# A change to a kernel

A Trainium2 kernel in raw Bass. Each change is traced through the code before it is run; then its result is given, and at the end why.

## The inputs

From the reference program:

~~~python
kernel_name = 'mk_vit_tower_d4_tok_img256_r4_57e772'
~~~

The reference program's inputs, by name, type and shape:

~~~text
x: float32 [128, 64, 64, 3]
L0_tok_input_grid: float32 [64, 64, 2]
L0_tok_P_w: float32 [5, 32]
L0_tok_P_b: float32 [32]
L0_tok_spec_wr: float32 [4, 32, 32, 16, 16]
L0_tok_spec_wi: float32 [4, 32, 32, 16, 16]
L0_tok_conv_w: float32 [4, 32, 32, 3, 3]
L0_tok_conv_b: float32 [4, 32]
L0_tok_Q1_w: float32 [32, 32]
L0_tok_Q1_b: float32 [32]
L0_tok_Q2_w: float32 [32, 1]
L0_tok_Q2_b: float32 [1]
L0_attn_Wq: float32 [64, 64]
L0_attn_bq: float32 [64]
L0_attn_Wk: float32 [64, 64]
L0_attn_bk: float32 [64]
L0_attn_Wv: float32 [64, 64]
L0_attn_bv: float32 [64]
L0_attn_Wl: float32 [64, 64]
L0_attn_bl: float32 [64]
L0_attn_gamma: float32 [64]
L0_attn_beta: float32 [64]
L0_ffn_ln1_w: float32 [64]
L0_ffn_ln2_w: float32 [64]
L0_ffn_wq: float32 [64, 64]
L0_ffn_wk: float32 [32, 64]
L0_ffn_wv: float32 [32, 64]
L0_ffn_wo: float32 [64, 64]
L0_ffn_router_w: float32 [8, 64]
L0_ffn_w1: float32 [8, 170, 64]
L0_ffn_w2: float32 [8, 64, 170]
L0_ffn_w3: float32 [8, 170, 64]
L1_attn_ln1_g: float32 [64]
L1_attn_ln1_b: float32 [64]
L1_attn_qkv_w: float32 [64, 192]
L1_attn_qkv_b: float32 [192]
L1_attn_bias_table: float32 [1023]
L1_attn_scale: float32 []
L1_attn_proj_w: float32 [64, 64]
L1_attn_proj_b: float32 [64]
L1_attn_ln2_g: float32 [64]
L1_attn_ln2_b: float32 [64]
L1_ffn_W1: float32 [64, 256]
L1_ffn_b1: float32 [256]
L1_ffn_Wg: float32 [256, 8]
L1_ffn_bg: float32 [8]
L1_ffn_Wd: float32 [8, 256, 64]
L1_ffn_bd: float32 [8, 64]
L2_attn_ln1_g: float32 [64]
L2_attn_ln1_b: float32 [64]
L2_attn_Wx: float32 [64, 256]
L2_attn_bx: float32 [256]
L2_attn_Wq: float32 [32, 4]
L2_attn_Wk: float32 [32, 4]
L2_attn_Wv: float32 [32, 32]
L2_attn_Wo: float32 [256, 64]
L2_attn_bo: float32 [64]
L2_attn_ln2_g: float32 [64]
L2_attn_ln2_b: float32 [64]
L2_attn_W1: float32 [64, 256]
L2_attn_b1: float32 [256]
L2_attn_W2: float32 [256, 64]
L2_attn_b2: float32 [64]
L2_ffn_sW1: float32 [64, 64]
L2_ffn_sb1: float32 [64]
L2_ffn_sW2: float32 [64, 128]
L2_ffn_sb2: float32 [128]
L2_ffn_sW3: float32 [128, 64]
L2_ffn_sb3: float32 [64]
L2_ffn_eW1: float32 [4, 64, 128]
L2_ffn_eb1: float32 [4, 128]
L2_ffn_eW2: float32 [4, 128, 64]
L2_ffn_eb2: float32 [4, 64]
L2_ffn_eW3: float32 [4, 64, 64]
L2_ffn_eb3: float32 [4, 64]
L2_ffn_gW: float32 [64, 4]
L2_ffn_gb: float32 [4]
L3_attn_Wq: float32 [64, 512]
L3_attn_Wk: float32 [64, 512]
L3_attn_Wv: float32 [64, 512]
L3_attn_Wo: float32 [512, 64]
L3_ffn_Wg: float32 [64, 8]
L3_ffn_bg: float32 [8]
L3_ffn_W1: float32 [8, 64, 128]
L3_ffn_b1: float32 [8, 128]
L3_ffn_W2: float32 [8, 128, 64]
L3_ffn_b2: float32 [8, 64]
~~~

## The kernel

This version passes the check below. Parts that the changes do not touch are left out, as marked.

~~~python
import numpy as np
import concourse.bass as bass
from concourse import mybir
from contextlib import ExitStack
F32 = mybir.dt.float32
ACT = mybir.ActivationFunctionType
ALU = mybir.AluOpType
AX = mybir.AxisListType
IMGS, ROWS, COLS, WID, LAYERS = 128, 64, 64, 32, 4
MX, MY = 16, 16
J = ROWS // 2
PIX = J * COLS
MODES = 2 * MX * MY
CH = 512
PAIRS = IMGS // 2
XT = IMGS * 6 // 128
ET = 2 + XT
# ... lines 18 to 22 left out
def tokenizer_constants():
# ... lines 24 to 26 left out
    fwd = np.zeros((4, 32, 4, 4, 2, 2, 8, 8))
    inv = np.zeros((8, 8, 2, 4, 2, 16, 32))
    for k, (px, py) in enumerate(cls):
# ... lines 30 to 33 left out
        fwd[:, :, :, k, :, 0], fwd[:, :, :, k, :, 1] = np.cos(ang), -np.sin(ang)
        c = np.where(ky == 0, 1.0, 2.0)[:, None, None, None] / (ROWS * COLS)
        row = 2 * np.arange(16)[None, :] + s[:, None]
        ang = 2 * np.pi * (kx[:, None, None, None, None] * row[:, :, None] / ROWS
                           + ky[:, None, None, None] * w / COLS)
        inv[:, :, 0, k], inv[:, :, 1, k] = c * np.cos(ang), -c * np.sin(ang)
    sign = np.where(np.arange(128) // 32 % 2 == 0, 1.0, -1.0).reshape(128, 1)
    return (np.ascontiguousarray(fwd.reshape(128, 4, 4, 2, 128), np.float32),
            np.ascontiguousarray(inv.reshape(128, 4, 2, CH), np.float32),
            np.ascontiguousarray(sign, np.float32), np.eye(128, dtype=np.float32))
def build_tokenizer(nc, x_pairs, grid_rows, embed_w, embed_b, spec_uv, conv_w, conv_b, q1_w, q1_b, q2_w, q2_b,
                    fwd_dram, inv_dram, sign_dram, eye_dram, tok, h_dram, g_dram, m_dram):
    with ExitStack() as ctx:
        sb = lambda n, s: ctx.enter_context(nc.sbuf_tensor(n, s, F32))
        pb = lambda n, k: ctx.enter_context(nc.psum_tensor(n, [128, k, CH], F32))
        sem = lambda n: ctx.enter_context(nc.semaphore(n))
        PADDED = PIX + 2 * COLS
        spectra = sb("spectra", [128, IMGS * 128])
        g_img = spectra[:].rearrange("p (n m) -> p n m", n=IMGS)
        rows_flat = sb("rows_in", [128, 2 * PADDED])
# ... lines 54 to 60 stand in the diff
        inverse = work[:, 0:2048].rearrange("p (y g h x) -> p y g h x", y=2, g=4, h=2)
        spectral = work[:, 2048:4096]
        plane_of = [spectra[:, 2304 * t:2304 * t + 2304] if t < 7 else work[:, 0:2304] for t in range(ET)]
        planes = [ap[:, 0:PLANE] for ap in plane_of]
        inner = [ap[:, PITCH + 1:PITCH + 1 + J * PITCH].rearrange("p (j w) -> p j w", w=PITCH)[:, :, 0:COLS]
# ... lines 66 to 74 stand in the diff
        eye = sb("eye", [128, 128])
        sign = sb("sign", [128, 1])
        expand_bd = sb("expand_bd", [128, 64])
        embed_t = sb("embed_t", [128, 32])
        x_conv = sb("x_conv", [128, 64])
        conv_bd = sb("conv_bd", [128, 3, 64])
        conv_t = sb("conv_taps", [128, 3, 3, WID])
        conv_bias = sb("conv_bias", [128, 1])
        q1_t = sb("q1_taps", [128, 32])
        q1_bias = sb("q1_bias", [128, 1])
# ... lines 85 to 95 stand in the diff
        grid_pad = scratch("grid_pad", (2, 3, PLANE))
        x_slots = scratch("x_slots", (IMGS, 4, 3, RUN))
# ... lines 98 to 104 stand in the diff
        expand_in = sem("expansion_loaded")
        late_in = sem("late_constants_loaded")
        zeroed = sem("tiles_zeroed")
        pads_zeroed = sem("pads_zeroed")
        conv_in = sem("conv_weights_loaded")
        q_ready = sem("q_bias_scaled")
        basis_in = sem("basis_loaded")
        tile_in = [sem(f"tile_loaded{t}") for t in range(ET)]
# ... lines 113 to 124 left out
        z_done = sem("z_done")
# ... lines 126 to 128 left out
        a_copied = sem("inverse_copied")
        l1_done = sem("inverse_summed")
        h_new = sem("h_new")
        flip_done = sem("flip_done")
        turned_copied = sem("turned_copied")
        rows_folded = sem("rows_folded")
        cols_folded = sem("cols_folded")
        fwd_done = sem("fwd_done")
        g_ready = sem("g_ready")
        h_stored = [sem(f"h_stored{u}") for u in range(2)]
        g_stored = [sem(f"g_stored{u}") for u in range(2)]
        q1_done = sem("q1_done")
        q1_scaled = sem("q1_scaled")
        q1_leaky = sem("q1_leaky")
# ... lines 143 to 157 stand in the diff
                eng.wait_ge(signal, value)
        def pe_need(pe, signal, value):
            if not (isinstance(value, int) and value <= 0):
                pe.wait_ge(signal, value)
                pe.nop(nofuse=True)
        def sp_need(sp, signal, value):
            need(sp, signal, value)
            sp.wait_ge(zeroed, NZERO)
        def looped(eng, start, end):
            return nc.Fori(start, end, engines=bass.OrderedEngineSet([eng.engine]),
                           hint_back_edge=eng.engine == mybir.EngineType.PE)
        def over_layer(eng, body):
            body(0)
            with looped(eng, 1, NP - 1) as i:
                body(i)
            body(NP - 1)
        def over_head(eng, body):
            body(0)
            body(1)
            with looped(eng, 2, NP - 1) as i:
# ... lines 178 to 182 left out
        XSTORES = 16 * (ET // 2)
        x_tiles = x_pairs.rearrange("n (a p) x -> p (n a) x", a=2)
        def sp_embed_loads(sp):
            for t in range(2):
                sp.wait_ge(zeroed, 2 * t + 2)
                sp.dma_start(inner[t][0:2, :, :],
                             grid_rows[2 * t:2 * t + 2, :].rearrange("p (j w) -> p j w", w=COLS)).then_inc(tile_in[t], 16)
            sp.dma_start(eye[:], eye_dram).then_inc(basis_in, 16)
            for t in range(2, ET):
                sp.wait_ge(zeroed, 3 + t)
                sp.dma_start(inner[t], x_tiles[t - 2, :, :].rearrange("p (j w) -> p j w", w=COLS)).then_inc(tile_in[t], 16)
                if t == 2:
                    sp.dma_start(fwd[:], fwd_dram).then_inc(basis_in, 16)
        def sp_store_plane(sp, t):
            sp.wait_ge(tile_in[t], 16)
            sp.wait_ge(zeroed, NZERO)
# ... lines 199 to 202 left out
        def sp_store_spectrum(sp, t):
            sp.wait_ge(g_ready, t + 1)
            sp.wait_ge(zeroed, NZERO)
            if t < 2:
                sp.dma_start(grid_spec[3 * t:3 * t + 3, :, :].rearrange("p r m -> p (r m)"),
                             modes_out[t % 2][0:3, :]).then_inc(g_stored[t % 2], 16)
            else:
                sp.dma_start(x_spec[:, t - 2, :, :].rearrange("g r m -> g (r m)"), modes_out[t % 2][:])\
                    .then_inc(g_stored[t % 2], 16)
        def sp_slot(sp, slot):
            start, rows = ROW_START[slot], ROW_SET[slot]
            sp.wait_ge(pad_stored, 16 * ET)
# ... lines 215 to 218 left out
        def sp_expansion(sp):
            for ri in range(2):
                for s in range(2):
                    cols = slice(32 * ri, 32 * ri + 32)
                    at = 6 * s + ri
                    sp.dma_start(expand_bd[at:at + 5:2, cols], embed_w[2:5, :]).then_inc(expand_in, 16)
                    sp.dma_start(expand_bd[at + 12:at + 15:2, cols], embed_w[0:2, :]).then_inc(expand_in, 16)
                    sp.dma_start(expand_bd[at + 16:at + 17, cols], embed_b.rearrange("(o c) -> o c", o=1)).then_inc(expand_in, 16)
# ... lines 227 to 229 left out
        def sp_late_constants(sp, r):
            column = lambda ap: ap.rearrange("(c o) -> c o", o=1)
            part, at = slice(32 * r, 32 * r + 32), 3 * r
# ... lines 233 to 255 left out
        def sp_grid_modes(sp):
            for u in range(2):
                sp.wait_ge(g_stored[u], 16)
            for g in range(4):
                at = 32 * g + 12
# ... lines 261 to 263 left out
        def sp_embed_stores(sp):
# ... lines 265 to 268 left out
            sp.wait_ge(pad_stored, 16 * ET)
            for u in range(2):
                sp.wait_ge(g_stored[u], XSTORES)
# ... lines 272 to 274 left out
        def sp_grid_rows(sp, u):
            for dx in range(3):
                at = 32 * dx + 12
# ... lines 278 to 284 left out
        def sp_h_rows(sp, u, n):
            for h in range(2):
                at = COLS + PIX // 2 * h
                sp.dma_start(rows_in[u][:, at:at + PIX // 2].rearrange("c (p x) -> c p x", p=4),
                             h_in[bass.ds(n, 1), h, :, :, :].rearrange("n c p x -> (n c) p x")).then_inc(rows_loaded[u], 16)
        def sp_conv_weights(sp, l):
            layer = lambda dy: conv_w[bass.ds(l, 1), dy, :, :, :].rearrange("l c x o -> (l c) x o")
            for a in range(2):
                for s in range(2):
                    at = 32 * (2 * a + s)
                    for so in range(2):
                        sp.dma_start(conv_t[at:at + 32, :, so, :], layer(s - so + 1)).then_inc(conv_in, 16)
                    sp.dma_start(conv_t[at:at + 32, :, 2, :], layer(0 if s else 2)).then_inc(conv_in, 16)
            for k in range(4):
                sp.dma_start(conv_bias[32 * k:32 * k + 32, :],
                             conv_b[bass.ds(l, 1), :].rearrange("l (c o) -> (l c) o", o=1)).then_inc(conv_in, 16)
        NCONV = 16
        def sp_store_rows(sp, u, n, layers):
            sp.wait_ge(h_new, 2 * (layers + n) + 2)
            sp.wait_ge(zeroed, NZERO)
            for p in range(4):
# ... lines 306 to 353 stand in the diff
                if a >= 1:
                    sp_store_mixed(sp, l, a - 1)
                if kind == "first" and a >= 4:
                    sp_late_constants(sp, a - 4)
            if kind == "first":
                sp.wait_ge(slots_stored, 16 * 8)
                sp_grid_rows(sp, 0)
                sp_x_rows(sp, 0, 0)
            else:
                for u in range(2):
                    sp_need(sp, h_stored[u], 64 * NP * l)
                sp_need(sp, pads_zeroed, l)
# ... lines 366 to 380 stand in the diff
                    n = 2 * i + u
                    if not is_last(n):
                        sp_need(sp, a_done, 2 * (layers + n))
                        sp_load_modes(sp, 1 - u, n + 1)
                    if not is_first(n) and not is_last(n):
                        sp_need(sp, z_done, layers + n)
                        rows(sp, 1 - u, n + 1)
                    if kind == "last":
# ... lines 389 to 427 stand in the diff
            sp_embed_loads(sp)
            sp.wait_ge(zeroed, NZERO)
            for t in range(ET):
                sp_store_plane(sp, t)
            sp.dma_start(sign[:], sign_dram).then_inc(basis_in, 16)
            sp_expansion(sp)
            sp_load_weights(sp, 0, 0)
# ... lines 435 to 438 left out
            sp_mix(sp, 0, "first")
            sp_layer(sp, 0, "first")
            with sp.Fori(1, LAST) as l:
                sp_mix(sp, l, "mid")
                sp_layer(sp, l, "mid")
            sp_mix(sp, LAST, "last")
            sp_layer(sp, LAST, "last")
# ... lines 446 to 453 stand in the diff
                nc.gpsimd.memset(planes[t], 0.0).then_inc(zeroed, 1)
                pool.wait_ge(zeroed, 2 * t + 1)
                nc.gpsimd.memset(inner[t], 1.0).then_inc(zeroed, 1)
            for t in range(2, ET):
                nc.gpsimd.memset(planes[t], 0.0).then_inc(zeroed, 1)
            nc.gpsimd.memset(expand_bd[:], 0.0).then_inc(zeroed, 1)
            nc.gpsimd.memset(embed_t[:], 0.0).then_inc(zeroed, 1)
            nc.gpsimd.memset(x_conv[:], 0.0).then_inc(zeroed, 1)
            nc.gpsimd.memset(q2_bd[:], 0.0).then_inc(zeroed, 1)
# ... lines 463 to 468 stand in the diff
            if a == 0:
                pe.wait_ge(modes_loaded[u], 32 * (i + NP * l + 1))
                pe.nop(nofuse=True)
            pe_need(pe, a_copied, 2 * n + a)
            for s in range(2):
                for k in range(4):
                    for p in range(4):
                        last = nc.tensor.matmul(ab[32 * p:32 * p + 32, s, 128 * k:128 * k + 128], mode_tile[u][:, k, a, :],
                                                inv[:, k, s, 128 * p:128 * p + 128], start=True, stop=True)
            last.then_inc(a_done, 1)
        def pe_x_conv(pe, u, i, l):
            n = 2 * i + u + PAIRS * l
            pe_need(pe, z_free, 2 * n)
            pe.wait_ge(x_rows_in[u], 48 * (i + 1))
            pe.nop(nofuse=True)
            if isinstance(n, int) and n < 2:
                pe_need(pe, grid_rows_in[u], 48)
            for s in range(2):
                if s == 1:
                    pe.wait_ge(g_ready, ET + n - 1)
# ... lines 489 to 494 left out
            last.then_inc(z_done, 1)
        def pe_conv(pe, u, i, kind, l):
            n = 2 * i + u + PAIRS * l
            pe_need(pe, z_free, 2 * n)
            pe.wait_ge(rows_loaded[u], 32 * (i + NP * (l - 1) + 1))
            pe.nop(nofuse=True)
            SHIFTED = ((1, slice(0, COLS), slice(0, COLS)), (0, slice(1, COLS), slice(0, COLS - 1)),
                       (2, slice(0, COLS - 1), slice(1, COLS)))
            def moving(part, p, down, cols):
                start = COLS * (1 + down)
                return rows_in[u][part, start:start + PIX].rearrange("c (h q j w) -> c q h j w", h=2, q=4, w=COLS)[:, p, :, :, cols]
            for so in range(2):
                if so == 1 and kind != "last":
                    pe.wait_ge(g_ready, ET + n - 1)
                    pe.nop(nofuse=True)
                for dx, out, src in SHIFTED:
                    for p in range(4):
                        for a in range(2):
                            part = slice(64 * a, 64 * a + 64)
                            nc.tensor.matmul(section(zb[32 * p:32 * p + 32, 2 * a + so, :])[:, :, :, out],
                                             conv_t[part, dx, so, :], moving(part, p, 0, src), start=(dx == 1), stop=False)
            for dx, out, src in SHIFTED:
                for p in range(4):
                    for a in range(2):
                        for s in range(2):
                            part = slice(32 * (2 * a + s), 32 * (2 * a + s) + 32)
                            last = nc.tensor.matmul(section(zb[32 * p:32 * p + 32, 2 * a + 1 - s, :])[:, :, :, out],
                                                    conv_t[part, dx, 2, :], moving(part, p, -1 if s else 1, src),
                                                    start=False, stop=(dx == 2))
            last.then_inc(z_done, 1)
        def pe_flip(pe, g, q):
            pe.wait_ge(cols_folded, 2 * g + q + 1)
            pe.nop(nofuse=True)
            pe_need(pe, turned_copied, 2 * g + q)
            for x in range(2):
                for b in range(4):
                    last = nc.tensor.transpose(tb[:, x, 128 * b:128 * b + 128], folded[:, q, x, b, :], eye[:])
            last.then_inc(flip_done, 1)
        by_mode = lambda ap: ap.rearrange("p (r a y b) -> p r a y b", r=2, a=8, y=2)
        def pe_forward(pe, n, before, layers, q):
            g = n + before
            pe.wait_ge(turned_copied, 2 * g + q + 1)
            pe.nop(nofuse=True)
            if q == 0:
                pe_need(pe, z_free, 2 * (layers + n) + (2 if is_last(n) else 3))
# ... lines 540 to 551 stand in the diff
            pe.nop(nofuse=True)
            if q == 0:
                pe_need(pe, g_ready, t - 1)
            bank = zb[:, 2 + t % 2, :].rearrange("p (r x a y b) -> p r x a y b", r=2, x=2, a=8, y=2)
            for x in range(2):
                for p in range(4):
                    last = nc.tensor.matmul(bank[:, :, x, :, q, :], turned[q][:, x, p, :], fwd[:, p, 2 * x + q, tile_s(t), :],
                                            start=(q == 0 and x == 0 and p == 0), stop=(q == 1 and x == 1 and p == 3))
            last.then_inc(fwd_done, 1)
        def pe_q1(pe, u, m, r):
            if r == 0:
                pe.wait_ge(h_new, 2 * (PAIRS * LAST + m) + 2)
                pe.nop(nofuse=True)
                pe_need(pe, tok_ready, m)
            pe_need(pe, q1_leaky, 2 * m + r)
            for k in range(4):
                for p in range(2):
                    part = slice(32 * (2 * r + p), 32 * (2 * r + p) + 32)
                    last = nc.tensor.matmul(tb[32 * k:32 * k + 32, p, :], q1_t[part, :], rows_out[u][part, CH * k:CH * k + CH],
# ... lines 571 to 579 left out
        def pe_pair(pe, u, i, kind, l):
            n = 2 * i + u
            before, layers = ET + PAIRS * l, PAIRS * l
# ... lines 583 to 612 left out
        def pe_last(pe, kind, l):
            before, layers = ET + PAIRS * l, PAIRS * l
# ... lines 615 to 624 left out
        def _(pe):
# ... lines 626 to 631 left out
            def expand(i):
                if i == 0:
                    pe.wait_ge(expand_in, 16 * 15)
                    pe.wait_ge(x_modes_in, 16 * 8)
                    pe.wait_ge(g_ready, ET)
                    pe.wait_ge(turned_copied, 2 * ET)
                elif i >= 2:
                    pe.wait_ge(expand_act, i - 1)
                    pe.wait_ge(expand_dve, i - 1)
                pe.nop(nofuse=True)
                for px in range(2):
                    for g in range(4):
                        rows = slice(32 * g, 32 * g + 24)
                        last = nc.tensor.matmul(xbank[i % 2][g][64 * px:64 * px + 64, :], expand_bd[rows, :],
                                                x_modes[rows, 4 * i:4 * i + 4, 128 * px:128 * px + 128], start=True, stop=True)
                last.then_inc(expanded, 1)
            def mix(l, first):
                if first:
                    for i in range(8):
                        expand(i)
                    pe.wait_ge(expand_act, 8)
                    pe.wait_ge(expand_dve, 8)
                else:
                    pe_need(pe, z_free, 2 * PAIRS * l)
# ... lines 656 to 673 stand in the diff
                pe.nop(nofuse=True)
                pe.wait_ge(mixed_dve, 8 * (l + 1))
                pe.nop(nofuse=True)
                pe.wait_ge(conv_in, 64 + 16 * NCONV * l)
                pe.nop(nofuse=True)
            pe.wait_ge(basis_in, 32)
            for t in range(ET + 1):
                if t >= 1:
                    pe_tile_forward(pe, t - 1, 0)
                    pe_flip(pe, t - 1, 1)
                    pe_tile_forward(pe, t - 1, 1)
                if t < ET:
                    pe_flip(pe, t, 0)
            mix(0, True)
            mix_out(0)
            pe.wait_ge(late_in, 16 * NLATE)
            pe.nop(nofuse=True)
            for dx in range(3):
                last = nc.tensor.matmul(ab[32 * dx:32 * dx + 32, 0, 0:64], embed_t[:], conv_bd[:, dx, :],
                                        start=True, stop=True)
            last.then_inc(x_conv_done, 1)
            pe_need(pe, x_conv_ready, 1)
            run("first", 0)
            with pe.Fori(1, LAST) as l:
# ... lines 698 to 700 left out
            mix(LAST, False)
            mix_out(LAST)
            run("last", LAST)
        @block.scalar
        def _(act):
# ... lines 706 to 721 stand in the diff
                nc.scalar.activation(by_row[:, r, :].rearrange("p (b n) -> p b n", b=2), tb[:], ACT.Identity,
# ... lines 723 to 731 stand in the diff
                def next_inverse(a):
                    if not is_last(n):
                        inverse_copy(n + 1 + layers, a)
                if is_first(n):
                    inverse_copy(n + layers, 0)
                    inverse_copy(n + layers, 1)
                if kind == "last":
                    if not (isinstance(n, int) and n < 2):
# ... lines 740 to 747 left out
                g = n - 1 + ET + layers
# ... lines 749 to 756 left out
            def run(kind, l):
# ... lines 758 to 761 left out
                if kind != "last":
                    for q in range(2):
                        turned_copy(PAIRS - 1 + ET + PAIRS * l, q)
                    modes_copy(1, PAIRS - 1, l, NP - 1)
                else:
                    tokens(0, PAIRS - 2, NP - 1)
                    scaled(PAIRS - 1, 0)
                    scaled(PAIRS - 1, 1)
                    tokens(1, PAIRS - 1, NP - 1)
            def mix(l, first):
                if first:
                    for i in range(8):
                        act.wait_ge(expanded, i + 1)
                        for g in range(2):
                            at = 128 * (32 * g + 4 * i)
                            last = nc.scalar.activation(spectra[:, at:at + CH], xbank[i % 2][g], ACT.Identity)
# ... lines 778 to 786 stand in the diff
                    act.wait_ge(x_conv_done, 1)
                    nc.scalar.activation(x_conv[0:96, :], ab[0:96, 0, 0:64], ACT.Identity).then_inc(x_conv_ready, 1)
                run(kind, l)
            for t in range(ET):
                for q in range(2):
# ... lines 792 to 798 stand in the diff
            act.wait_ge(q_ready, 1)
            layer(LAST, "last")
        @block.vector
        def _(dve):
            def inverse_sums(n, a):
                dve.wait_ge(a_copied, 2 * n + a + 1)
                need(dve, spec_ready, 2 * n)
                up, low = (inv_copy[a][:, :, 256 * x:256 * x + 256].rearrange("p s (y m) -> p s y m", y=2) for x in range(2))
# ... lines 807 to 809 left out
            def spectral_rows(n):
                dve.wait_ge(l1_done, 2 * n + 2)
                need(dve, z_free, 2 * n)
                base, delta = (inverse[:, y, :, :, :].rearrange("p g h (j w) -> p (g h j) w", w=COLS // 2) for y in range(2))
                halves = spectral.rearrange("p (r v w) -> p r v w", v=2, w=COLS // 2)
                nc.vector.tensor_tensor(halves[:, :, 0, :], base, delta, ALU.add).then_inc(spec_ready, 1)
                nc.vector.tensor_tensor(halves[:, :, 1, :], base, delta, ALU.subtract).then_inc(spec_ready, 1)
            def new_rows(u, n, kind, l, i):
                g = n + PAIRS * l
                need(dve, h_stored[u], 64 * (NP * l + i) if kind != "last" else 64 * NP * LAST)
                if kind != "last":
                    dve.wait_ge(rows_folded, ET + g - 1)
# ... lines 822 to 824 left out
                dve.wait_ge(z_done, g + 1)
# ... lines 826 to 840 left out
            def fold_cols(g):
                dve.wait_ge(rows_folded, g + 1)
                v = by_row[:].rearrange("p x (j v w) -> p (x j) v w", v=2, w=COLS // 2)
                for y, op in ((0, ALU.add), (1, ALU.subtract)):
                    need(dve, flip_done, 2 * g + y - 1)
                    nc.vector.tensor_tensor(folded[:, y, :, :, :].rearrange("p x b (j w) -> p (x b j) w", w=COLS // 2),
                                            v[:, :, 0, :], v[:, :, 1, :], op).then_inc(cols_folded, 1)
            def fold_tile(t):
                dve.wait_ge(tile_in[t], 16)
                dve.wait_ge(zeroed, ET + 2)
# ... lines 851 to 853 left out
            def fold_pair(u, n, layers):
                dve.wait_ge(h_new, 2 * (layers + n) + 2)
# ... lines 856 to 858 left out
            def pair(u, i, kind, l):
                n, layers = 2 * i + u, PAIRS * l
# ... lines 861 to 863 left out
                if is_first(n):
                    inverse_sums(n + layers, 0)
                    inverse_sums(n + layers, 1)
                    spectral_rows(n + layers)
                new_rows(u, n, kind, l, i)
                next_inverse(0)
                if kind == "last":
# ... lines 871 to 873 left out
                    if not is_last(n):
                        spectral_rows(n + 1 + layers)
# ... lines 876 to 878 left out
                fold_pair(u, n, layers)
                next_inverse(1)
                fold_cols(ET + layers + n)
                if not is_last(n):
                    spectral_rows(n + 1 + layers)
            def head(m, r):
# ... lines 885 to 891 stand in the diff
                def body(i):
                    for u in range(2):
                        pair(u, i, kind, l)
                (over_head if kind == "last" else over_layer)(dve, body)
# ... lines 896 to 901 stand in the diff
                        dve.wait_ge(expanded, i + 1)
                        for g in range(2, 4):
                            at = 128 * (32 * g + 4 * i)
                            last = nc.vector.tensor_copy(spectra[:, at:at + CH], xbank[i % 2][g])
                        last.then_inc(expand_dve, 1)
                else:
                    need(dve, z_done, PAIRS * l)
                    for u in range(2):
                        nc.vector.memset(rows_in[u][:, 0:COLS], 0.0)
                        last = nc.vector.memset(rows_in[u][:, COLS + PIX:PADDED], 0.0)
# ... lines 912 to 926 stand in the diff
            dve.wait_ge(basis_in, 48)
            mix(0, True)
            dve.wait_ge(late_in, 16 * NLATE)
            dve.wait_ge(conv_in, 64)
            nc.vector.tensor_scalar(q1_bias01[:], q1_bias[:], 0.01, None, ALU.mult).then_inc(q_ready, 1)
            run("first", 0)
            with dve.Fori(1, LAST) as l:
# ... lines 934 to 936 left out
            mix(LAST, False)
            dve.wait_ge(conv_in, 64 + 16 * NCONV * LAST)
            run("last", LAST)
# ... lines 940 to 948 left out
def block_constants():
# ... lines 950 to 957 left out
    sign = np.where(np.arange(hd) < hd // 2, -1.0, 1.0)
# ... lines 959 to 964 left out
    c["before"] = np.tile((e[None, :] < e[:, None]).astype(np.float32).reshape(1, 64), (128, 1))
# ... lines 966 to 1093 left out
def packed(parts):
    total = sum(np.asarray(v).shape[1] for v in parts.values())
    out, at, where = np.zeros((128, total), np.float32), 0, {}
# ... lines 1097 to 1163 left out
    def sem(self, stage, who):
        return self.sems[stage, who]
# ... lines 1166 to 1171 left out
    def need(self, who, step, u):
        self.eng.wait_ge(self.s.sem(self.stage, who), self.s.count(self.stage, who, step, u, self.it))
        if self.apart:
            self.eng.nop(nofuse=True)
# ... lines 1176 to 1182 left out
def build_blocks(nc, tok, out_dram, weights_dram, consts_dram, where_w, where_c):
    with ExitStack() as ctx:
        sb = lambda n, s: ctx.enter_context(nc.sbuf_tensor(n, s, F32))
        sem = lambda n: ctx.enter_context(nc.semaphore(n))
        wts = sb("weights", [128, weights_dram.shape[1]])
        cst = sb("constants", [128, consts_dram.shape[1]])
        def W(name):
            src, where = (wts, where_w) if name in where_w else (cst, where_c)
            p, at, n = where[name]
# ... lines 1192 to 1197 left out
        Q, K = per("qt", [128, BLK]), per("kt", [128, BLK])
# ... lines 1199 to 1219 left out
        eye = W("eye")
# ... lines 1221 to 1233 left out
        def moments_vector(d, tag, src, first=None):
            for u in R:
                if first:
                    first(u)
                else:
                    d.eng.wait_ge(sig.sem(d.before, "dve"), sig.count(d.before, "dve", "h", u, d.it))
# ... lines 1240 to 1257 left out
        def ln_vector(d, tag, src, dst, first=None, out=None):
# ... lines 1259 to 1324 left out
        at = lambda t: 128 * (2 * (t % 2) + t // 2)
# ... lines 1326 to 1360 left out
        def rank_vector(d, score, n, k, before, after, to=None):
# ... lines 1362 to 1855 left out
        def small_softmax(d, src, n, after, exp_step, at=96, who="pe", by_half=lambda ap: ap):
# ... lines 1857 to 1875 left out
        def small_exp(a, n, step, at=96):
# ... lines 1877 to 2536 left out
        first = where_w["l0a_beta"][1] + where_w["l0a_beta"][2]
# ... lines 2538 to 2540 left out
        def _(sp):
            sp.dma_start(cst[:], consts_dram).then_inc(loaded, 16)
            sp.dma_start(wts[:, 0:first], weights_dram[:, 0:first]).then_inc(loaded, 16)
# ... lines 2544 to 2548 left out
            sp.dma_start(wts[:, first:], weights_dram[:, first:]).then_inc(rest, 16)
# ... lines 2550 to 2639 left out
def kernel(**inputs):
# ... lines 2641 to 2650 left out
    scratch = lambda name, shape: nc.dram_tensor(name, shape, F32, kind="Internal").ap()
# ... lines 2652 to 2661 left out
~~~

## The check

Each version is built for the chip and then run in the instruction-level simulator with its race detector on. The run must end, and the outputs must be finite and agree with the reference within bounds. A version can fail by a data race, a semaphore race, a deadlock, NaN or inf, wrong values, a read of memory that it has not written, or a refusal by the build. The simulator fills memory that was never written with NaN and refuses most reads of bytes that still belong to an earlier tile. The race detector takes semaphore waits and drains, with what follows from them, as order. Queue order serves between TensorE's matmuls and transposes, except in the row-tile case below; on another engine it does not order a compute instruction's write after an earlier compute instruction's read, whatever the distance. It also counts as data races, when nothing orders them, two engines on one PSUM bank and 32-partition quadrant, reads included; two matmuls from different row tiles of one tiling mode into one bank and quadrant; and two Pool instructions in which different Q7 cores both read or both write the same 16 partitions, the cores being counted from each operand's start partition. A wait on an engine's compute instruction covers its earlier compute instructions. Most reads of SBUF or PSUM bytes last written under another tensor's name are refused, padding included.

## Change 1, to the kernel above

~~~diff
--- before.py
+++ after.py
@@ -54,7 +54,7 @@
         rows_in = [rows_flat[:, PADDED * u:PADDED * u + PADDED] for u in range(2)]
         rows_flat_out = sb("rows_out", [128, 2 * PIX + 4160])
         rows_out = [rows_flat_out[:, PIX * u:PIX * u + PIX] for u in range(2)]
-        mixed = [rows_flat_out[:, 4096 + 2048 * v:4096 + 2048 * v + 2048] for v in range(2)]
+        mixed = [rows_flat_out[:, at:at + 2048] for at in (4096, 6144, 0, 2048)]
         x_modes = rows_flat_out[:, 0:8192].rearrange("p (n m) -> p n m", m=MX * MY)
         x_rows = [ap.rearrange("p (a n) -> p a n", a=2) for ap in (rows_flat[:, 0:4160], rows_flat_out[:, 4096:8256])]
         work = sb("work", [128, 4096])
@@ -66,9 +66,11 @@
                  for ap in plane_of]
         by_row = sb("by_row", [128, 2, 1024])
         folded = sb("folded", [128, 2, 2, 4, 128])
-        inv_copy = [sb("inv_copy", [128, 2, CH])[:], spectra[:, 15360:16384].rearrange("p (s x) -> p s x", s=2)]
-        turned = [sb(f"turned{q}", [128, 2, 4, 128]) for q in range(2)]
-        modes_out = [sb(f"modes_out{u}", [128, MODES]) for u in range(2)]
+        turned_both = sb("turned", [128, 2, 2, 4, 128])
+        inv_copy = [sb(f"inv_copy{a}", [128, 2, CH]) for a in range(2)]
+        turned = [turned_both[:, q, :, :, :] for q in range(2)]
+        modes_out = [inv_copy[0][:, u, :] for u in range(2)]
+        tok_out = [spectra[:, CH * u:CH * u + CH] for u in range(2)]
         mode_tile = [sb(f"mode_tile{u}", [128, 4, 2, WID]) for u in range(2)]
         fwd = sb("fwd_basis", [128, 4, 4, 2, 128])
         inv = sb("inv_basis", [128, 4, 2, CH])
@@ -85,11 +87,13 @@
         q1_bias01 = sb("q1_bias01", [128, 1])
         q2_bd = sb("q2_bd", [128, 4])
         q2_bias = sb("q2_bias", [128, 1])
-        uv = [sb(f"uv{u}", [128, 2, MY, WID]) for u in range(2)]
+        uv_flat = [sb("uv", [128, 2048])[:], by_row[:].rearrange("p x n -> p (x n)"),
+                   folded[:].rearrange("p y x b n -> p (y x b n)"), turned_both[:].rearrange("p q x b n -> p (q x b n)")]
+        uv = [ap.rearrange("p (x r y o) -> p x r y o", x=2, r=2, y=MY) for ap in uv_flat]
         zb, ab, tb = pb("zbank", 4), pb("abank", 2), pb("tbank", 2)
         gb = zb[:, 3, :]
-        mix_lo = [zb[:, 0:2, :], ab[:, 0:2, :]]
-        mix_hi = [zb[:, 2:4, :], tb[:, 0:2, :]]
+        mix_bank = [[zb[:, y, :] for y in range(4)], [ab[:, 0, :], ab[:, 1, :], tb[:, 0, :], tb[:, 1, :]]]
+        mix_half = [[zb[:, 0:2, :], zb[:, 2:4, :]], [ab[:, 0:2, :], tb[:, 0:2, :]]]
         xbank = [[zb[:, g, :] for g in range(4)], [ab[:, 0, :], ab[:, 1, :], tb[:, 0, :], tb[:, 1, :]]]
         scratch = lambda name, shape: nc.dram_tensor(name, shape, F32, kind="Internal").ap()
         x_pad = scratch("x_pad", (IMGS, 2, 3, PLANE))
@@ -98,7 +102,6 @@
         grid_slots = scratch("grid_slots", (4, 3, RUN))
         x_spec = scratch("x_spec", (IMGS, 6, 2, MX * MY))
         grid_spec = scratch("grid_spec", (6, 2, MX * MY))
-        g_half = scratch("g_half", (2 * WID, 2, IMGS, 128))
         m_img = scratch("m_img", (IMGS, 4, 8, CH))
         h_sec = h_dram.rearrange("n a s c (p x) -> n p c (a s) x", p=4)
         h_in = h_dram.rearrange("n a s c (p h x) -> n h (a s c) p x", p=4, h=2)
@@ -143,15 +146,14 @@
         q2_done = sem("q2_done")
         tok_ready = sem("tok_ready")
         tok_stored = [sem(f"tok_stored{u}") for u in range(2)]
-        g_in = sem("spectra_loaded")
-        uv_in = [sem(f"uv_loaded{u}") for u in range(2)]
+        uv_in = [sem(f"uv_loaded{v}") for v in range(4)]
         uv_ready = sem("uv_signed")
         mix_done = sem("mix_done")
         mixed_act = sem("mixed_copied_act")
         mixed_dve = sem("mixed_copied_dve")
-        m_stored = [sem(f"m_stored{u}") for u in range(2)]
+        m_stored = [sem(f"m_stored{v}") for v in range(4)]
         NP = PAIRS // 2
-        NZERO = ET + 2 + 7
+        NZERO = ET + 2 + 8
         LAST = LAYERS - 1
         def need(eng, signal, value):
             if not (isinstance(value, int) and value <= 0):
@@ -306,48 +308,47 @@
                 sp.dma_start(h_sec[bass.ds(n, 1), p, :, :, :].rearrange("n c g x -> (n c) g x"),
                              rows_out[u][32 * p:32 * p + 32, :].rearrange("c (g x) -> c g x", g=4))\
                     .then_inc(h_stored[u], 16)
-        def sp_store_modes(sp, u, n, before):
-            sp.wait_ge(g_ready, before + n + 1)
-            sp.wait_ge(zeroed, NZERO)
-            for a in range(2):
-                sp.dma_start(g_half[:, :, bass.ds(2 * n + a, 1), :].rearrange("p r a m -> p r (a m)"),
-                             modes_out[u][64 * a:64 * a + 64, 0:256].rearrange("p (r m) -> p r m", r=2))\
-                    .then_inc(g_stored[u], 16)
         def sp_store_tokens(sp, u, n):
             sp.wait_ge(tok_ready, n + 1)
             sp.wait_ge(zeroed, NZERO)
             for k in range(4):
                 for h in range(2):
                     sp.dma_start(tok[bass.ds(2 * n + k // 2, 1), k % 2, 16 * h:16 * h + 16, :].rearrange("g (p j) w -> (g p) j w", p=4),
-                                 modes_out[u][k:k + 97:32, 256 * h:256 * h + 256].rearrange("p (j w) -> p j w", w=COLS))\
+                                 tok_out[u][k:k + 97:32, 256 * h:256 * h + 256].rearrange("p (j w) -> p j w", w=COLS))\
                         .then_inc(tok_stored[u], 16)
         def sp_load_modes(sp, u, n):
             for a in range(2):
                 sp.dma_start(mode_tile[u][:, :, a, :],
                              m_img[bass.ds(2 * n + a, 1), :, :, :].rearrange("n k b (m o) -> (n b m) k o", o=WID))\
                     .then_inc(modes_loaded[u], 16)
-        def sp_load_spectra(sp, imgs):
-            for part in range(4):
-                px, ri = part // 2, part % 2
-                sp.dma_start(g_img[32 * part:32 * part + 32, imgs, :].rearrange("p n m -> p (n m)"),
-                             g_half[32 * px:32 * px + 32, ri, imgs, :].rearrange("c n m -> c (n m)")).then_inc(g_in, 16)
-        EARLY = slice(0, 116)
-        LATE = (slice(116, 120), slice(120, IMGS))
         def sp_load_weights(sp, l, a):
-            v = a % 2
-            sp_need(sp, mix_done, 8 * l + a - 1)
+            v = a % 4
+            if a >= 4:
+                sp.wait_ge(mix_done, 8 * l + a - 3)
+                sp.wait_ge(zeroed, NZERO)
+            elif a == 0:
+                sp_need(sp, mix_done, 8 * l)
+            elif a == 1:
+                sp.wait_ge(cols_folded, 2 * (ET + PAIRS * l))
+                sp.wait_ge(zeroed, NZERO)
+            elif a == 2:
+                sp.wait_ge(flip_done, 2 * (ET + PAIRS * l))
+                sp.wait_ge(zeroed, NZERO)
+            else:
+                sp.wait_ge(fwd_done, 2 * (ET + PAIRS * l))
+                sp.wait_ge(zeroed, NZERO)
             for px in range(2):
-                sp.dma_start(uv[v][64 * px:64 * px + 64, :, :, :].rearrange("p a y o -> p (a y o)"),
+                sp.dma_start(uv[v][64 * px:64 * px + 64, px, :, :, :].rearrange("p r y o -> p (r y o)"),
                              spec_uv[bass.ds(l, 1), 8 * px + a, :, :].rearrange("l p n -> (l p) n")).then_inc(uv_in[v], 16)
         def sp_store_mixed(sp, l, a):
             sp.wait_ge(mixed_act, 8 * l + a + 1)
             sp.wait_ge(zeroed, NZERO)
             sp.wait_ge(mixed_dve, 8 * l + a + 1)
             sp.wait_ge(zeroed, NZERO)
-            sp.dma_start(m_img[:, :, a, :], mixed[a % 2].rearrange("p (k x) -> p k x", k=4)).then_inc(m_stored[a % 2], 16)
+            sp.dma_start(m_img[:, :, a, :], mixed[a % 4].rearrange("p (k x) -> p k x", k=4)).then_inc(m_stored[a % 4], 16)
         def sp_mix(sp, l, kind):
             for a in range(8):
-                if a >= 2 or (a == 1 and kind == "first"):
+                if a >= 4 or (a >= 1 and kind == "first"):
                     sp_load_weights(sp, l, a)
                 if kind == "first" and a in (1, 2, 3, 4):
                     sp_slot(sp, a - 1)
@@ -366,15 +367,15 @@
                 sp_h_rows(sp, 0, 0)
                 sp_h_rows(sp, 1, 1)
             sp_store_mixed(sp, l, 7)
-            for u in range(2):
-                sp.wait_ge(m_stored[u], 16 * 4 * (l + 1))
+            for v in range(4):
+                sp.wait_ge(m_stored[v], 16 * 2 * (l + 1))
                 sp.wait_ge(zeroed, NZERO)
             sp_load_modes(sp, 0, 0)
             if kind == "first":
                 sp_grid_rows(sp, 1)
                 sp_x_rows(sp, 1, 1)
         def sp_layer(sp, l, kind):
-            before, layers = ET + PAIRS * l, PAIRS * l
+            layers = PAIRS * l
             rows = sp_x_rows if kind == "first" else sp_h_rows
             def body(i):
                 for u in range(2):
@@ -389,39 +390,20 @@
                         if not (isinstance(n, int) and n < 3):
                             sp_store_tokens(sp, 1 - u, n - 3)
                         continue
-                    if not (isinstance(n, int) and n < 2):
-                        sp_store_modes(sp, u, n - 2, before)
                     if not is_first(n):
                         sp_store_rows(sp, 1 - u, n - 1, layers)
-                    if isinstance(n, int) and n == PAIRS - 2 and kind != "first":
-                        for w in range(2):
-                            sp.wait_ge(g_stored[w], XSTORES + 32 * (NP * l + 29))
-                            sp.wait_ge(zeroed, NZERO)
-                        sp_load_spectra(sp, EARLY)
+                    if isinstance(n, int) and n == PAIRS - 2:
                         sp_load_weights(sp, l + 1, 0)
-                        sp_load_weights(sp, l + 1, 1)
             (over_head if kind == "last" else over_layer)(sp, body)
             if kind == "last":
                 for n in range(PAIRS - 3, PAIRS):
                     sp_store_tokens(sp, n % 2, n)
                 return
-            if kind == "first":
-                sp_need(sp, z_done, PAIRS)
-                sp_load_spectra(sp, EARLY)
-                sp_load_weights(sp, l + 1, 0)
-                sp_load_weights(sp, l + 1, 1)
-            sp_store_modes(sp, 0, PAIRS - 2, before)
-            for w in range(2):
-                sp.wait_ge(g_stored[w], XSTORES + 32 * (NP * l + 31))
-                sp.wait_ge(zeroed, NZERO)
-            sp_load_spectra(sp, LATE[0])
             sp_store_rows(sp, 1, PAIRS - 1, layers)
             sp_conv_weights(sp, l + 1)
-            sp_store_modes(sp, 1, PAIRS - 1, before)
-            for w in range(2):
-                sp.wait_ge(g_stored[w], XSTORES + 32 * NP * (l + 1))
-                sp.wait_ge(zeroed, NZERO)
-            sp_load_spectra(sp, LATE[1])
+            for a in range(1, 4):
+                sp_load_weights(sp, l + 1, a)
+        mixed_of = lambda a, py: mixed[a % 4].rearrange("p (x b y n) -> p b y x n", x=2, b=2, y=8)[:, py, :, :, :]
         block = ctx.enter_context(nc.Block())
         @block.sync
         def _(sp):
@@ -446,8 +428,9 @@
             for u in range(2):
                 sp.wait_ge(tok_stored[u], 128 * NP)
                 sp.wait_ge(h_stored[u], 64 * NP * LAST)
-                sp.wait_ge(g_stored[u], XSTORES + 32 * NP * LAST)
-                sp.wait_ge(m_stored[u], 16 * 4 * LAYERS)
+                sp.wait_ge(g_stored[u], XSTORES)
+            for v in range(4):
+                sp.wait_ge(m_stored[v], 16 * 2 * LAYERS)
         @block.gpsimd
         def _(pool):
             for t in range(2):
@@ -463,6 +446,7 @@
             nc.gpsimd.memset(conv_bd[:], 0.0).then_inc(zeroed, 1)
             nc.gpsimd.memset(rows_flat[:], 0.0).then_inc(zeroed, 1)
             nc.gpsimd.memset(rows_flat_out[:], 0.0).then_inc(zeroed, 1)
+            nc.gpsimd.memset(uv_flat[0], 0.0).then_inc(zeroed, 1)
         section = lambda ap: ap.rearrange("c (h j w) -> c h j w", h=2, w=COLS)
         def pe_inverse(pe, u, i, l, a):
             n = 2 * i + u + PAIRS * l
@@ -540,12 +524,10 @@
             for p in range(4):
                 for s in range(2):
                     for x in range(2):
-                        for a in range(2):
-                            at = 32 * (2 * a + x)
-                            last = nc.tensor.matmul(by_mode(gb[at:at + 32, 0:256])[:, :, :, q, :],
-                                                    turned[q][:, x, 2 * a + s, 32 * p:32 * p + 32],
-                                                    fwd[:, p, 2 * x + q, s, :], start=(q == 0 and p == 0 and s == 0),
-                                                    stop=(q == 1 and p == 3 and s == 1))
+                        last = nc.tensor.matmul(by_mode(gb[64 * x:64 * x + 64, 0:256])[:, :, :, q, :],
+                                                turned[q][:, x, s:4:2, 32 * p:32 * p + 32],
+                                                fwd[:, p, 2 * x + q, s, :], start=(q == 0 and p == 0 and s == 0),
+                                                stop=(q == 1 and p == 3 and s == 1))
             last.then_inc(fwd_done, 1)
         def pe_tile_forward(pe, t, q):
             pe.wait_ge(turned_copied, 2 * t + q + 1)
@@ -656,18 +638,15 @@
                     pe_need(pe, g_ready, ET + PAIRS * l)
                     pe_need(pe, a_copied, 2 * PAIRS * l)
                     pe_need(pe, turned_copied, 2 * (ET + PAIRS * l))
-                    pe_need(pe, g_in, 192 * l)
                 for a in range(8):
                     pe.wait_ge(uv_ready, 8 * l + a + 1)
                     pe.nop(nofuse=True)
                     pe_need(pe, mixed_act, 8 * l + a - 1)
                     pe_need(pe, mixed_dve, 8 * l + a - 1)
                     for y in range(MY):
-                        for px in range(2):
-                            part = slice(64 * px, 64 * px + 64)
-                            bank = (mix_hi if px else mix_lo)[a % 2][:, y // 8, :]
-                            last = nc.tensor.matmul(bank[:, 64 * (y % 8):64 * (y % 8) + 64].rearrange("p (r o) -> p r o", r=2),
-                                                    g_img[part, :, 16 * a + y], uv[a % 2][part, :, y, :], start=True, stop=True)
+                        out = mix_bank[a % 2][y // 4][:, 128 * (y % 4):128 * (y % 4) + 128]
+                        last = nc.tensor.matmul(out.rearrange("p (x r o) -> p x r o", x=2, r=2),
+                                                g_img[:, :, 16 * a + y], uv[a % 4][:, :, :, y, :], start=True, stop=True)
                     last.then_inc(mix_done, 1)
             def mix_out(l):
                 pe.wait_ge(mixed_act, 8 * (l + 1))
@@ -706,16 +685,24 @@
             def inverse_copy(n, a):
                 act.wait_ge(a_done, 2 * n + a + 1)
                 need(act, l1_done, 2 * n + a - 1)
-                nc.scalar.activation(inv_copy[a], ab[:], ACT.Identity).then_inc(a_copied, 1)
+                nc.scalar.activation(inv_copy[a][:], ab[:], ACT.Identity).then_inc(a_copied, 1)
             def turned_copy(g, q):
                 act.wait_ge(flip_done, 2 * g + q + 1)
                 need(act, fwd_done, 2 * g + q - 1)
-                nc.scalar.activation(turned[q][:].rearrange("p x b n -> p x (b n)"), tb[:], ACT.Identity)\
+                nc.scalar.activation(turned[q].rearrange("p x b n -> p x (b n)"), tb[:], ACT.Identity)\
                     .then_inc(turned_copied, 1)
             def modes_copy(u, n, l, i):
                 act.wait_ge(fwd_done, 2 * (ET + PAIRS * l + n) + 2)
-                act.wait_ge(g_stored[u], XSTORES + 32 * (NP * l + i))
-                nc.scalar.activation(modes_out[u][:, 0:256], gb[:, 0:256], ACT.Identity).then_inc(g_ready, 1)
+                act.nop(nofuse=True)
+                for x in range(2):
+                    for a in range(2):
+                        at = 64 * x + 32 * a
+                        for r in range(2):
+                            part = slice(64 * x + 32 * r, 64 * x + 32 * r + 32)
+                            image = g_img[part, 2 * n + a, :] if isinstance(n, int) else \
+                                g_img[part, bass.ds(2 * n + a, 1), :].rearrange("p n m -> p (n m)")
+                            last = nc.scalar.activation(image, gb[at:at + 32, 128 * r:128 * r + 128], ACT.Identity)
+                last.then_inc(g_ready, 1)
             def scaled(m, r):
                 act.wait_ge(q1_done, 2 * m + r + 1)
                 need(act, q1_leaky, 2 * m + r - 1)
@@ -723,9 +710,8 @@
                                      bias=q1_bias01[:], scale=0.01).then_inc(q1_scaled, 1)
             def tokens(u, m, i):
                 act.wait_ge(q2_done, m + 1)
-                act.wait_ge(g_stored[u], XSTORES + 32 * NP * LAST)
                 need(act, tok_stored[u], 128 * i)
-                nc.scalar.activation(modes_out[u][:], tb[:, 0, :], ACT.Identity, bias=q2_bias[:]).then_inc(tok_ready, 1)
+                nc.scalar.activation(tok_out[u], tb[:, 0, :], ACT.Identity, bias=q2_bias[:]).then_inc(tok_ready, 1)
             def pair(u, i, kind, l):
                 n, layers = 2 * i + u, PAIRS * l
                 late = not is_first(n)
@@ -778,9 +764,9 @@
                         last.then_inc(expand_act, 1)
                 for a in range(8):
                     act.wait_ge(mix_done, 8 * l + a + 1)
-                    need(act, m_stored[a % 2], 16 * (4 * l + a // 2))
-                    nc.scalar.activation(mixed[a % 2][:, 0:1024].rearrange("p (b n) -> p b n", b=2), mix_lo[a % 2], ACT.Identity)\
-                        .then_inc(mixed_act, 1)
+                    need(act, m_stored[a % 4], 16 * (2 * l + a // 4))
+                    nc.scalar.activation(mixed_of(a, 0), mix_half[a % 2][0].rearrange("p b (y x n) -> p (b y) x n", y=4, x=2),
+                                         ACT.Identity).then_inc(mixed_act, 1)
             def layer(l, kind):
                 mix(l, kind == "first")
                 if kind == "first":
@@ -792,7 +778,7 @@
                     turned_copy(t, q)
                 act.wait_ge(fwd_done, 2 * t + 2)
                 need(act, g_stored[t % 2], 16 * (t // 2))
-                nc.scalar.activation(modes_out[t % 2][:], zb[:, 2 + t % 2, :], ACT.Identity).then_inc(g_ready, 1)
+                nc.scalar.activation(modes_out[t % 2], zb[:, 2 + t % 2, :], ACT.Identity).then_inc(g_ready, 1)
             layer(0, "first")
             with act.Fori(1, LAST) as l:
                 layer(l, "mid")
@@ -885,7 +871,7 @@
                 dve.wait_ge(q1_scaled, 2 * m + r + 1)
                 if r == 0:
                     need(dve, q2_done, m)
-                nc.vector.scalar_tensor_tensor(out=turned[r][:].rearrange("p x b n -> p x (b n)"), in0=tb[:],
+                nc.vector.scalar_tensor_tensor(out=turned[r].rearrange("p x b n -> p x (b n)"), in0=tb[:],
                                                scalar=q1_bias[:], in1=by_row[:, r, :].rearrange("p (b n) -> p b n", b=2),
                                                op0=ALU.add, op1=ALU.max).then_inc(q1_leaky, 1)
             def run(kind, l):
@@ -896,6 +882,9 @@
                 if kind == "last":
                     for r in range(2):
                         head(PAIRS - 1, r)
+            def clear(v):
+                for x in range(2):
+                    nc.vector.memset(uv_flat[v][64 * x:64 * x + 64, 1024 * (1 - x):1024 * (1 - x) + 1024], 0.0)
             def mix(l, first):
                 if first:
                     for i in range(8):
@@ -912,15 +901,23 @@
                     last.then_inc(pads_zeroed, 1)
                 for a in range(9):
                     if a < 8:
-                        v = a % 2
-                        dve.wait_ge(uv_in[v], 32 * (4 * l + a // 2 + 1))
-                        flat = uv[v][:, 0, :, :].rearrange("p y o -> p (y o)")
+                        v = a % 4
+                        if a == 1:
+                            clear(v)
+                        elif a == 2:
+                            dve.wait_ge(flip_done, 2 * (ET + PAIRS * l))
+                            clear(v)
+                        elif a == 3:
+                            dve.wait_ge(fwd_done, 2 * (ET + PAIRS * l))
+                            clear(v)
+                        dve.wait_ge(uv_in[v], 32 * (2 * l + a // 4 + 1))
+                        flat = uv[v][:, :, 0, :, :].rearrange("p x y o -> p x (y o)")
                         nc.vector.tensor_scalar(flat, flat, sign[:], None, ALU.mult).then_inc(uv_ready, 1)
                     if a >= 1:
                         m = a - 1
                         dve.wait_ge(mix_done, 8 * l + m + 1)
-                        need(dve, m_stored[m % 2], 16 * (4 * l + m // 2))
-                        nc.vector.tensor_copy(mixed[m % 2][:, 1024:2048].rearrange("p (b n) -> p b n", b=2), mix_hi[m % 2])\
+                        need(dve, m_stored[m % 4], 16 * (2 * l + m // 4))
+                        nc.vector.tensor_copy(mixed_of(m, 1), mix_half[m % 2][1].rearrange("p b (y x n) -> p (b y) x n", y=4, x=2))\
                             .then_inc(mixed_dve, 1)
             for t in range(ET):
                 fold_tile(t)
~~~

### Trace

1. Hunks in order.
- `mixed`: four buffers at columns 4096, 6144, 0, 2048 of `rows_flat_out` instead of two.
- `turned` becomes views of `turned_both`, `inv_copy` two own tensors, `modes_out` views of `inv_copy[0]`, `tok_out` views of `spectra`.
- `uv`: four buffers; 0 own tensor, 1 on `by_row`, 2 on `folded`, 3 on `turned_both`. `mix_bank` and `mix_half` replace `mix_lo` and `mix_hi`.
- `g_half` and `g_in` go; `uv_in` and `m_stored` become four each; `NZERO` grows by 1.
- `sp_store_modes` and `sp_load_spectra` go; `sp_load_weights` gets a wait per `a`, `sp_store_mixed` goes modulo 4.
- `sp_layer`: weight 0 of the next layer at n = PAIRS-2, weights 1 to 3 at its end. Final waits follow.
- Pool: one more memset, `uv_flat[0]`.
- `pe_forward`: M = 64 matmuls. PE mix: one K = 128 matmul per `y`.
- ACT: `modes_copy` writes `g_img` directly; `tokens` writes `tok_out`; mix copies through `mixed_of`.
- DVE: `clear(v)`, a new mix loop, the other half of the mixed copy.

2. Sizes. `by_row` is 2*1024 = 2048, `folded` 2*2*4*128 = 2048, `turned_both` 2048, and `p (x r y o)` is 2*2*16*32 = 2048. SBUF shrinks: old inv_copy 4 KiB + turned 8 + modes_out 4 + uv 16 = 32; new 8 + 8 + 8 = 24 KiB. `NZERO` +1 matches the one added Pool memset.

3. `pe_forward`. The stationary `turned[q][:, x, s:4:2, 32p:32p+32]` is [128, 2, 32], so M = 64 in order (a, c), landing on partitions 64x+32a+c. ACT reads `gb[at:at+32, 128r:128r+128]` with `at = 64x+32a` and writes partitions 64x+32r of image 2n+a. The old path sent px, ri to partition 32(2px+ri), the same place. The `start` matmul clears quadrants 2x and 2x+1; the q = 1 columns are then first written with clear bits and overwrite. Values hold.

4. Block-diagonal weights. The DMA fills `uv[v][64px:..., px]`; the off-diagonal half is columns 1024(1-x), exactly what `clear` zeroes, and Pool does all of `uv_flat[0]`. Output columns are (x r o) in 128-column groups, four per bank. `mixed_of(a, py)` is [p, y8, x2, n64]; the PSUM side `p (b y) x n` is 8, 2, 64. Bank halves match: py = 0 is y 0-7, py = 1 is y 8-15. Values hold.

5. Do `modes_out` views on `inv_copy[0]` meet their DMA readers? `sp_embed_stores` waits `g_stored[u]` for `XSTORES`, and PE waits `x_modes_in` at 16*8 before `expand(0)`. The loads that raise `x_modes_in` are in left-out lines; where they follow that wait, the first inverse copy comes later through `expanded` and `a_done`. Nothing printed contradicts the order.

6. Does `tok_out` overwrite spectra still in use? `tokens` waits `q2_done` of the last layer, PE work issued after `mix(LAST)`. PE matmuls complete in program order, so the mix reads are done. `modes_copy` waits `fwd_done`, later than that layer's mix, so it is ordered too.

7. Are `mixed[2]` and `mixed[3]` free? PIX = 32*64 = 2048, so `rows_out[0]` is columns 0:2048 and `rows_out[1]` 2048:4096 of `rows_flat_out`. `mixed[2]` is 0:2048 and `mixed[3]` 2048:4096, the same bytes. The old buffers began at 4096, clear of `rows_out`. Readers of `rows_out` include the DMAs of `sp_store_rows`, which raise `h_stored[u]`.

8. Layer 0 end, then layer 1 mix. SP stores pair 62 from `rows_out[0]` in the body for n = 63 and pair 63 from `rows_out[1]` after the loop, then issues `sp_conv_weights(1)` and weights 1, 2, 3. In ACT's mix(1), a = 2 runs
`act.wait_ge(mix_done, 8 * l + a + 1)` = 11 and `need(act, m_stored[a % 4], 16 * (2 * l + a // 4))` = `m_stored[2]` at 32, met by layer 0's two stores of that buffer. Then it writes `mixed_of(2, 0)` over `rows_out[0]`.

9. Does `mix_done` 11 imply `h_stored[0]` at 64*32 = 2048? It rests on `uv_ready` 11, thus on `uv_in[2]`, a DMA issued after the pair-62 stores. SP issued those without waiting for completion; the waits of `sp_load_weights` for a = 2 are `flip_done` and `zeroed`. The Trainium skill's DMA page says completion is not FIFO per issuing engine and only the full semaphore count shows that data has moved. PE's other waits in `mix` are `z_free`, `g_ready`, `a_copied`, `turned_copied`, `mixed_*`; none depends on the last row stores.

10. Does another wait close it? `sp_need(sp, h_stored[u], 64 * NP * l)` stands in `sp_mix` after the whole `for a in range(8)` loop, so it comes too late for a = 2 and a = 3. DVE's `need(dve, h_stored[u], ...)` is in `new_rows`; for pair 62 its count covers stores only up to pair 60. ACT at a = 2, and DVE's `tensor_copy` into `mixed_of(2, 1)`, write bytes that the pair-62 DMA reads with nothing ordering them; a = 3 does the same against pair 63. This is a data race in layer 1.

11. `clear(1)` on `by_row`. In layer 1, DVE's last work of the previous run is `fold_cols(ET + 63)`, two ops reading `by_row`. Then come `need(dve, z_done, PAIRS * l)`, the pad memsets, `uv_in[0]` >= 96, the sign multiply of `uv[0]`, and `clear(1)` writing half of `by_row` in each partition half. Is there a wait that covers the `fold_cols` reads?

12. `z_done` 64 is the convolution of pair 63, which precedes `new_rows` of it. `uv_in[0]` comes from `sp_load_weights(sp, l + 1, 0)` at n = 62, whose wait is `mix_done` 8; it knows nothing of pair 63's fold. `cols_folded` is awaited by SP for a = 1, but DVE waits on `uv_in[1]` only after `clear(1)`. Queue order on VectorE does not order a write after an earlier read in the check, so this is a second race and it comes earlier. In layer 0, `expanded` follows `turned_copied` 2*ET and so the folds, which closes that layer.

13. `clear(2)` waits `flip_done` 2(ET+64l) and `clear(3)` waits `fwd_done` of the same count: the PE readers are finished, and `flip_done` itself implies `cols_folded`. Both closed.

14. Deadlock? Layer 1 weights 1 to 3 wait on counts that the previous layer produces without them. For a = 4 to 7, `mix_done` 8l+a-3 needs only mix a-4. No cycle shows.

15. Weighing. Values, sizes and engine operands hold. Two unordered overlaps remain: `clear(1)` after `fold_cols` on VectorE, met first, and `mixed[2]`/`mixed[3]` over the row-store DMAs. Neither depends on a lucky schedule for a detector that goes by waits. The forecast is a data race at the start of layer 1's mix.

Verdict before the run: it fails with a data race (chance of passing: 4 in 100).

### Result

The version was refused by the build.

~~~text
AssertionError: matmul: the stationary operand (lhsT) lowers to [[2048, 128], [256, 2], [1, 32]], which must be a [K, M] pattern with exactly one free dimension (got 3 dims including the partition dim); slice or rearrange lhsT so its free dims merge (the compiler back end: "RHS AP can only have one free dimension")
  line 172, in over_layer: body(0)
  line 611, in body: pe_pair(pe, u, i, kind, l)
  line 590, in pe_pair: pe_forward(pe, n - 1, before, layers, 0)
  line 527, in pe_forward: last = nc.tensor.matmul(by_mode(gb[64 * x:64 * x + 64, 0:256])[:, :, :, q, :],
~~~

## Trying a fix

The message rejects `pe_forward`'s stationary operand. In `turned[q][:, x, s:4:2, 32 * p:32 * p + 32]`, `[2048, 128]` is the partition dim, `[256, 2]` the two 128-column blocks `s` and `s + 2`, `[1, 32]` the channels. Step 256 is not 32, so the free dims cannot merge; the slice `s:4:2` sets it off. A repair needs one free dim: two M = 32 matmuls to partitions 64x + 32a keep the new order and leave `turned`, shared with the tile path, alone. The races of steps 10 and 12 stand behind it: SP must await `h_stored` before weights 1 to 3, and `clear(1)` must await `cols_folded`. The sign multiply also reads halves that `clear` has just written, with no wait on VectorE; multiplying only the loaded halves avoids that.

~~~diff
--- before.py
+++ after.py
@@ -402,4 +402,6 @@
             sp_store_rows(sp, 1, PAIRS - 1, layers)
             sp_conv_weights(sp, l + 1)
+            for u in range(2):
+                sp_need(sp, h_stored[u], 64 * NP * (l + 1))
             for a in range(1, 4):
                 sp_load_weights(sp, l + 1, a)
@@ -525,8 +527,10 @@
                 for s in range(2):
                     for x in range(2):
-                        last = nc.tensor.matmul(by_mode(gb[64 * x:64 * x + 64, 0:256])[:, :, :, q, :],
-                                                turned[q][:, x, s:4:2, 32 * p:32 * p + 32],
-                                                fwd[:, p, 2 * x + q, s, :], start=(q == 0 and p == 0 and s == 0),
-                                                stop=(q == 1 and p == 3 and s == 1))
+                        for a in range(2):
+                            at = 64 * x + 32 * a
+                            last = nc.tensor.matmul(by_mode(gb[at:at + 32, 0:256])[:, :, :, q, :],
+                                                    turned[q][:, x, 2 * a + s, 32 * p:32 * p + 32],
+                                                    fwd[:, p, 2 * x + q, s, :], start=(q == 0 and p == 0 and s == 0),
+                                                    stop=(q == 1 and p == 3 and s == 1))
             last.then_inc(fwd_done, 1)
         def pe_tile_forward(pe, t, q):
@@ -904,4 +908,5 @@
                         v = a % 4
                         if a == 1:
+                            dve.wait_ge(cols_folded, 2 * (ET + PAIRS * l))
                             clear(v)
                         elif a == 2:
@@ -912,6 +917,9 @@
                             clear(v)
                         dve.wait_ge(uv_in[v], 32 * (2 * l + a // 4 + 1))
-                        flat = uv[v][:, :, 0, :, :].rearrange("p x y o -> p x (y o)")
-                        nc.vector.tensor_scalar(flat, flat, sign[:], None, ALU.mult).then_inc(uv_ready, 1)
+                        for x in range(2):
+                            part = slice(64 * x, 64 * x + 64)
+                            flat = uv[v][part, x, 0, :, :].rearrange("p y o -> p (y o)")
+                            last = nc.vector.tensor_scalar(flat, flat, sign[part, :], None, ALU.mult)
+                        last.then_inc(uv_ready, 1)
                     if a >= 1:
                         m = a - 1
~~~

Each stationary slice is now 32 contiguous channels, and each quadrant of `gb` gets its own `start`. The waits use reachable counts: 64 * NP * (l + 1) row-store increments and 2 * (ET + PAIRS * l) column folds. Weights 2 and 3 carry the store order through `uv_in` and `uv_ready` to ACT and DVE. Remaining risk: another refused operand in the mix or `modes_copy`, or an overlap resting on left-out lines. A pass is more likely than not. Chance of passing: 72 in 100.

The patched version passed the check.

The run confirms that the patched version builds and passes; it was not run on a chip. The split cures the refusal and gives up the M = 64 merge. The three ordering edits were not tested alone. Awaiting `h_stored` before weight 1 orders more than needed, and "SP must await" is too strong: ACT and DVE could wait instead. That the race of step 10 "stands behind" the refusal is not settled either, as the hindsight explains. "With no wait" overlooks `dve.wait_ge(uv_in[v], ...)`, which does not cover `clear`.

## Why change 1 failed

The build decides this case. The rule comes from its message: lhsT must be a [K, M] pattern with exactly one free dimension, so being two clean strides inside one tensor is not enough. Before the change each matmul took 32 adjacent columns of a single block, which is one free dimension. The two channel blocks of an image pair were separate matmuls then, so their distance in `turned` did not matter.

On a chip. The build refuses this version, so no program exists and nothing reaches a chip.

The trace in hindsight. Step 3 went wrong. It wrote "is [128, 2, 32], so M = 64" and closed with "Values hold", assuming that a stationary operand may have two free dimensions. Forming the steps and comparing with the other printed stationary operands would have raised the question. Step 15 repeats the error in "engine operands hold", and its forecast of a data race is not what the check reported.

Step 2 miscounts: an old `uv` is 2*16*32 = 1024 elements, 4 KiB, so the two take 8 KiB. Old and new totals are both 24 KiB; nothing shrinks.

Steps 11 and 12 named `clear(1)` after `fold_cols`, and steps 8 to 10 the overlap of `mixed[2]` and `mixed[3]` with the row stores. The patched version adds a wait for each, but no run reported either race: the build stopped first, and the next run had both waits. By the printed code and the check's rule, the race of step 12 stands. Step 10's "nothing ordering them" says more than the code shows. Within one queue of one DMA engine a later packet's write comes after an earlier packet's read, so the later `uv_in` load orders the row-store reads on each ring that both use; across engines nothing is ordered. Whether that overlap is a race turns on how the packets are spread.

Step 15's "Two unordered overlaps remain" also leaves one out: the sign multiply reads columns of the off-diagonal halves that `clear(v)` has just written, and no wait covers that write.

To carry over. When a change gives a matmul a new lhsT slice, for example to merge several matmuls into one, write out its [step, count] list and check that the free dimensions merge into one, before tracing values or races.
